# A change to a kernel

A Trainium2 kernel in raw Bass. Each change is traced through the code before it is run; then its result is given, and at the end why.

## The inputs

From the reference program:

~~~python
kernel_name = 'mk_xattn_seq_d1_seqx_r2_aae670'
_drawn_inputs = setup_inputs
def setup_inputs(seed: int=0):
    np.random.seed(seed)
    _w = jnp.asarray
    def _rec_inputs():
        import jax
        import jax.numpy as jnp
        _rk = jax.random.key(seed)
        x = -0.000125 + 0.9999 * jax.random.normal(jax.random.fold_in(_rk, 1), (8, 100, 1024), jnp.float32)
        _lenS = 100 - jax.random.randint(jax.random.fold_in(_rk, 7), (8,), 0, max(1, 100 // 4) + 1, jnp.int32)
        _lenS2 = 722 - jax.random.randint(jax.random.fold_in(_rk, 8), (8,), 0, max(1, 722 // 4) + 1, jnp.int32)
        _ctx_1024P = jax.random.normal(jax.random.fold_in(_rk, 11), (8, 16, 512), jnp.float32)
        _ctx_1024c = jax.random.dirichlet(jax.random.fold_in(_rk, 511), 0.3 * jnp.ones((16,), jnp.float32), (8, 722))
        _ctx_1024t = jnp.einsum('bsk,bkd->bsd', _ctx_1024c, _ctx_1024P)
        _ctx_1024t = _ctx_1024t * jax.lax.rsqrt(jnp.mean(jnp.square(_ctx_1024t)) + 1e-12) * 0.953939
        ctx_1024 = 4.13588e-05 + 0.999923 * (_ctx_1024t + 0.3 * jax.random.normal(jax.random.fold_in(_rk, 611), (8, 722, 512), jnp.float32))
        return (x, ctx_1024)
    x, ctx_1024 = _rec_inputs()
    def _L0_xattn_setup():
        import jax, jax.numpy as jnp
        import numpy as np
        EPS = 1e-06
        def _rmsnorm(x, w):
            var = jnp.mean(jnp.square(x), axis=-1, keepdims=True)
            return x * jax.lax.rsqrt(var + EPS) * w
        key = jax.random.key(seed)
        ks = jax.random.split(key, 6)
        B, N, M = (4, 2048, 1024)
        d_model, memory_dim = (1024, 512)
        hidden_states = jax.random.normal(ks[0], (B, N, d_model), dtype=jnp.float32)
        memory = jax.random.normal(ks[1], (B, M, memory_dim), dtype=jnp.float32)
        W_mem = jax.random.normal(ks[2], (d_model, memory_dim), dtype=jnp.float32) / np.sqrt(memory_dim)
        W_gate = jax.random.normal(ks[3], (d_model, 2 * d_model), dtype=jnp.float32) / np.sqrt(2 * d_model)
        b_gate = jax.random.normal(ks[4], (d_model,), dtype=jnp.float32) * 0.01
        norm_w = jnp.ones((d_model,), dtype=jnp.float32)
        return {'hidden_states': hidden_states, 'memory': memory, 'W_mem': W_mem, 'W_gate': W_gate, 'b_gate': b_gate, 'norm_w': norm_w}
    _L0_xattn_all = _L0_xattn_setup()
    _L0_xattn_in = {k: v for k, v in _L0_xattn_all.items() if k in ('W_mem', 'W_gate', 'b_gate', 'norm_w')}
    del _L0_xattn_all
    return {'x': x, 'ctx_1024': ctx_1024, 'L0_xattn_W_mem': _L0_xattn_in['W_mem'], 'L0_xattn_W_gate': _L0_xattn_in['W_gate'], 'L0_xattn_b_gate': _L0_xattn_in['b_gate'], 'L0_xattn_norm_w': _L0_xattn_in['norm_w']}
def setup_inputs(seed=0):
    import zlib
    import numpy as np
    out = dict(_drawn_inputs(seed))
    spreads = {'L0_xattn_norm_w': (1.0, 0.2)}
    factors = {'L0_xattn_b_gate': 50.344}
    for name, (base, spread) in spreads.items():
        noise = np.random.default_rng([zlib.crc32(name.encode()), seed]).standard_normal(out[name].shape)
        drawn = base * np.exp(spread * noise) if base else spread * noise
        out[name] = jnp.asarray(drawn.astype(out[name].dtype))
    for name, factor in factors.items():
        out[name] = (out[name] * factor).astype(out[name].dtype)
    return out
~~~

## The kernel

This version passes the check below. Parts that the changes do not touch are left out, as marked.

~~~python
from contextlib import ExitStack
import concourse.bass as bass
from concourse import mybir
B, N, D = 8, 100, 1024
M, C = 722, 512
P = 128
R = B * N
H = R // 2
KD, KC = D // P, C // P
MT = M // P
ML = M - MT * P
MH = M // 2
# ... lines 13 to 34 stand in the diff
    with top:
        def sb(scope, name, shape, dt=F32):
            return scope.enter_context(nc.sbuf_tensor(name, shape, dt))
        def sem(name):
            return top.enter_context(nc.semaphore(name))
        act_hi = sb(top, "act_hi", [P, KD, R], F32R)
        act_lo = sb(top, "act_lo", [P, KD, R], F32R)
        q_hi = sb(top, "q_hi", [P, KC, R], F32R)
        q_lo = sb(top, "q_lo", [P, KC, R], F32R)
        acc = sb(top, "acc", [P, KD, R])
        w_stage = sb(top, "w_stage", [P, 2, WB])
        w_hi = [sb(top, f"w_hi{i}", [P, WB], F32R) for i in range(2)]
        w_lo = [sb(top, f"w_lo{i}", [P, WB], F32R) for i in range(2)]
        ident = sb(top, "ident", [P, P])
        bias_t = sb(top, "bias_t", [P, KD])
        norm_t = sb(top, "norm_t", [P, KD])
        table_probe = sb(top, "table_probe", [P, 1])
# ... lines 52 to 69 left out
        mc = sb(top, "mc", [P, KD, R])
        x_again = sb(top, "x_again", [P, KD, R])
        gate = sb(top, "gate", [P, 2, BANK])
# ... lines 73 to 98 stand in the diff
        cn_in = [sem(f"cn_in{s}") for s in range(2)]
        const_in = sem("const_in")
        xa_in = sem("xa_in")
        stored = sem("stored")
        x_hi_done, x_lo_done = sem("x_hi_done"), sem("x_lo_done")
        w_hi_done, w_lo_done = sem("w_hi_done"), sem("w_lo_done")
        first_hi_done, first_lo_done = sem("first_hi_done"), sem("first_lo_done")
# ... lines 106 to 111 left out
        w_used = sem("w_used")
# ... lines 113 to 117 left out
        mc_made = sem("mc_made")
        gate_made = sem("gate_made")
        mean_made = sem("mean_made")
# ... lines 121 to 127 left out
        gx_saved = sem("gx_saved")
        mc_saved = sem("mc_saved")
        gate_summed = sem("gate_summed")
        gate_done = sem("gate_done")
        gated, fused = sem("gated"), sem("fused")
# ... lines 133 to 152 stand in the diff
            def load_x(k):
                sp.dma_start(acc[:, k, :], xT[k * P:(k + 1) * P, :]).then_inc(x_in[k], 16)
            def load_w(j, src, slot):
                if not isinstance(j, int) or j >= 2:
                    sp.wait_ge(w_lo_done, j - 1)
                sp.dma_start(w_stage[:, slot, :], src).then_inc(w_in[slot], 16)
# ... lines 159 to 165 left out
            def load_ctx(b, first=False):
# ... lines 167 to 170 left out
                if not first:
                    sp.wait_ge(cn_lo_done, 2 * b)
# ... lines 173 to 176 left out
            sp.dma_start(acc[:, 0, 0:H], xT[0:P, 0:H]).then_inc(x_first_in, 16)
            for i in range(2):
                cols = slice(i * C // 2, (i + 1) * C // 2)
# ... lines 180 to 186 stand in the diff
            load_x(4)
            load_x(5)
            load_w(2, w_mem[2], 0)
# ... lines 190 to 194 left out
            sp.dma_start(bias_t[:, :], b_gate).then_inc(const_in, 16)
# ... lines 196 to 211 left out
            load_w(J_MC + 3, w_mem_t[3], 1)
            load_w(J_G2, w_gate_mc[0], 0)
            sp.wait_ge(mc_made, 1)
# ... lines 215 to 223 stand in the diff
                (wh, wl), done = weight, None
                for wgt, part in ((wh, 0), (wh, 1), (wl, 0)):
                    for h, o in enumerate(outs):
                        done = nc.tensor.matmul(o, wgt, stream[h][part],
                                                start=first and wgt is wh and part == 0,
                                                stop=last and wgt is wl)
                return done
            def w_tile(slot, i):
                return w_hi[slot][:, i * P:(i + 1) * P], w_lo[slot][:, i * P:(i + 1) * P]
            def halves(hi, lo, k):
                return [(hi[:, k, h * H:(h + 1) * H], lo[:, k, h * H:(h + 1) * H]) for h in range(2)]
            pe.wait_ge(idle_work_set, 1)
            for _ in range(WARM_UP):
                nc.tensor.matmul(bank(7, P), idle_work[:, :], idle_work[:, :], start=True, stop=True)
# ... lines 238 to 253 stand in the diff
                    for c in range(KC):
                        done = three([bank(c, H), bank(c + 4, H)], w_tile(k // 2 % 2, k % 2 * 4 + c),
                                     halves(act_hi, act_lo, k), False, False)
                else:
                    for h in range(2):
                        for c in range(KC):
                            done = three([bank(c + 4 * h, H)], w_tile(k // 2 % 2, k % 2 * 4 + c),
                                         halves(act_hi, act_lo, k)[h:h + 1], False, True)
                            if (h, c) != (1, KC - 1):
# ... lines 263 to 277 stand in the diff
                    pe.wait_ge(w_lo_done, J_GX + 1 + b)
                    fill(0)
                pe.wait_ge(ct_lo_done, 2 * b + 2)
                pe.wait_ge(qb_copied, 2 * b + 2)
                for h in range(2):
                    at = h * (MH - 1)
                    for k in range(KC):
                        for lhs, rhs, part in ((qb_hi, ct_hi, 0), (qb_hi, ct_lo, 1), (qb_lo, ct_hi, 2)):
                            done = nc.tensor.matmul(bank(h, MH + 1, N), lhs[:, k, :],
# ... lines 287 to 302 left out
                for t in range(MT + 1):
                    if t in (0, 3):
                        pe.wait_ge(cn_lo_done, 2 * b + 1 + t // 3)
                    rows = P if t < MT else ML
                    for lhs, rhs, part in ((pt_hi, cn_hi, 0), (pt_hi, cn_lo, 1), (pt_lo, cn_hi, 2)):
                        done = nc.tensor.matmul(bank(PCB, C, N), lhs[0:rows, t, :], rhs[0:rows, t, :],
                                                start=t == 0 and part == 0, stop=t == MT and part == 2)
                done.then_inc(pc_made, 1)
                fill(3)
                pe.wait_ge(pc_scaled, b + 1)
                for c in range(KC):
                    done = nc.tensor.transpose(bank(PTB5, N, P, c * N), pc[:, c * P:(c + 1) * P],
                                               ident[0:N, 0:N])
                done.then_inc(pcT_made, 1)
            pe.wait_ge(consts_set, 1)
            pe.wait_ge(q_lo_done, KC)
# ... lines 319 to 327 stand in the diff
                    if free:
                        pe.wait_ge(mc_saved, 2 * q + u - 1)
                    for k in range(KC):
                        done = three([bank(2 * u, H), bank(2 * u + 1, H)], w_tile(slot, u * KC + k),
                                     halves(q_hi, q_lo, k), k == 0, k == KC - 1)
                    done.then_inc(mc_made, 1)
            pe.wait_ge(w_lo_done, J_MC + 1)
            for h in range(2):
                pe.wait_ge(at_lo_done, B // 2 if h == 0 else B)
                for k in range(KC):
                    done = three([bank(h, H)], w_tile(0, k), [halves(q_hi, q_lo, k)[h]], k == 0, k == KC - 1)
            done.then_inc(mc_made, 1)
            pe.wait_ge(gx_saved, 2 * B)
            mc_block(0, 0, False, first_tile=1)
            mc_block(1, 1, True)
# ... lines 343 to 398 stand in the diff
                act.wait_ge(w_in[slot], 8 * (j - slot) + 16)
                if free is not None:
                    act.wait_ge(*free)
                elif not isinstance(j, int) or j >= 2:
                    act.wait_ge(w_used, j - 1)
                home = slot if home is None else home
                nc.scalar.activation(w_hi[home][:, :], w_stage[:, slot, :], ACT.Copy).then_inc(w_hi_done, 1)
            def split_x(k):
                act.wait_ge(x_in[k], 16)
                nc.scalar.activation(act_hi[:, k, :], acc[:, k, :], ACT.Copy).then_inc(x_hi_done, 1)
# ... lines 409 to 415 left out
            def split_ctx(b, part):
# ... lines 417 to 421 left out
                else:
                    act.wait_ge(cn_in[1], 32 * b + 32)
                    nc.scalar.activation(cn_hi[:, 3:MT, :], cn_stage[:, 3:MT, :], ACT.Copy)
                    nc.scalar.activation(cn_hi[0:ML, MT, :], cn_stage[0:ML, MT, :],
                                         ACT.Copy).then_inc(cn_hi_done, 1)
            act.wait_ge(x_first_in, 16)
            nc.scalar.activation(act_hi[:, 0, 0:H], acc[:, 0, 0:H], ACT.Copy).then_inc(first_hi_done, 1)
            for i in range(2):
                cols = slice(i * C // 2, (i + 1) * C // 2)
                act.wait_ge(w_first_in[i], 16)
                nc.scalar.activation(w_hi[0][:, cols], w_stage[:, 0, cols], ACT.Copy).then_inc(first_hi_done, 1)
            act.wait_ge(x_in[0], 16)
# ... lines 434 to 440 stand in the diff
            split_x(4)
            split_w(2, 0)
            split_x(5)
# ... lines 444 to 465 left out
            def save_gate(b):
                nc.scalar.activation(acc[:, bass.ds(b, 1), 0:H].rearrange("p k r -> p (k r)"), bank(GXB, H),
                                     ACT.Copy).then_inc(gx_saved, 1)
            def step(b, slot, more):
                act.wait_ge(neg_top_set, b + 1)
                nc.scalar.activation(probs[:, :].rearrange("p (h m) -> p h m", h=2), scores, ACT.Exp,
                                     bias=neg_top[:, :], scale=float(D) ** -0.5,
                                     accum_out=row_sum[:, :]).then_inc(exp_done, 1)
                split_w(J_GX + 1 + b, 1 - slot)
                if not isinstance(b, int) or b > 0:
                    split_ctx(b, 1)
                if more:
                    copy_q(b + 1)
                act.wait_ge(probsT_made, b + 1)
                nc.scalar.activation(pt_hi[:, 0:MT, :], bank(PTB, MT * N).rearrange("p (t n) -> p t n", n=N),
                                     ACT.Copy)
                nc.scalar.activation(pt_hi[0:ML, MT, :], bank(PTB5, N, ML, KC * N), ACT.Copy).then_inc(pt_hi_done, 1)
                if more:
                    split_ctxT(b + 1)
                act.wait_ge(pc_made, b + 1)
                act.wait_ge(inv_set, b + 1)
                nc.scalar.activation(pc[:, :], bank(PCB, C, N), ACT.Copy,
                                     scale=row_inv[:, :]).then_inc(pc_scaled, 1)
                act.wait_ge(pcT_made, b + 1)
                if more:
                    save_gate(b)
                nc.scalar.activation(q_hi[:, :, bass.ds(b * N, N)],
                                     bank(PTB5, KC * N).rearrange("p (c n) -> p c n", n=N),
# ... lines 494 to 500 stand in the diff
            step(1, 1, True)
            with act.Fori(1, B // 2 - 1) as i:
                step(2 * i, 0, True)
# ... lines 504 to 509 left out
            def mc_tile(k, u):
                act.wait_ge(mc_made, k + 1)
                src = ps[:, 2 * u * BANK:(2 * u + 2) * BANK].rearrange("p (h m) -> p h m", h=2)[:, :, 0:H]
                nc.scalar.activation(act_hi[:, bass.ds(k, 1), :].rearrange("p k (h r) -> p (k h) r", h=2), src,
                                     ACT.Copy)
# ... lines 515 to 526 stand in the diff
                mc_tile(2 * q + 1, 1)
                if q < 2:
                    split_w(J_MC + 2 + q, q, (mc_made, 2 * q + 2))
# ... lines 530 to 572 stand in the diff
                return nc.vector.tensor_tensor(out, whole, hi.bitcast(F32), ALU.subtract)
            def split_w(j, slot, home=None):
                dve.wait_ge(w_hi_done, j + 1)
                home = slot if home is None else home
                minus(w_lo[home][:, :], w_stage[:, slot, :], w_hi[home][:, :]).then_inc(w_lo_done, 1)
            def split_x(k):
                dve.wait_ge(x_hi_done, k + 1)
                minus(act_lo[:, k, :], acc[:, k, :], act_hi[:, k, :]).then_inc(x_lo_done, 1)
# ... lines 581 to 585 left out
            def split_ctx(b, part):
# ... lines 587 to 589 left out
                else:
                    minus(cn_lo[:, 3:MT, :], cn_stage[:, 3:MT, :], cn_hi[:, 3:MT, :])
                    minus(cn_lo[0:ML, MT, :], cn_stage[0:ML, MT, :], cn_hi[0:ML, MT, :]).then_inc(cn_lo_done, 1)
            nc.vector.memset(idle_work[:, :], 0.0).then_inc(idle_work_set, 1)
            dve.wait_ge(first_hi_done, 1)
            minus(act_lo[:, 0, 0:H], acc[:, 0, 0:H], act_hi[:, 0, 0:H]).then_inc(first_lo_done, 1)
            for i in range(2):
                cols = slice(i * C // 2, (i + 1) * C // 2)
                dve.wait_ge(first_hi_done, i + 2)
                minus(w_lo[0][:, cols], w_stage[:, 0, cols], w_hi[0][:, cols]).then_inc(first_lo_done, 1)
            dve.wait_ge(x_hi_done, 1)
# ... lines 601 to 607 stand in the diff
            split_x(4)
            split_w(2, 0)
            split_x(5)
# ... lines 611 to 628 left out
            def save_gate(b):
                dve.wait_ge(w_used, J_GX + 1 + b)
                nc.vector.tensor_copy(acc[:, bass.ds(b, 1), H:R].rearrange("p k r -> p (k r)"),
                                      bank(GXB + 1, H)).then_inc(gx_saved, 1)
            def step(b, slot, more):
                for h in range(2):
                    dve.wait_ge(scores_made, 2 * b + h + 1)
                    nc.vector.reduce_max(top_score[:, h:h + 1], bank(h, MH + 1, N), AX.X).then_inc(top_found, 1)
                dve.wait_ge(top_found, 2 * b + 2)
                nc.vector.tensor_scalar(neg_top[:, :], top_score[:, 0:1], top_score[:, 1:2],
                                        -float(D) ** -0.5, ALU.max, ALU.mult).then_inc(neg_top_set, 1)
                if more:
                    copy_q(b + 1)
                split_w(J_GX + 1 + b, 1 - slot)
                dve.wait_ge(exp_done, b + 1)
                nc.vector.reciprocal(row_inv[:, :], row_sum[:, :]).then_inc(inv_set, 1)
                dve.wait_ge(pt_hi_done, b + 1)
                minus(pt_lo[:, 0:MT, :], bank(PTB, MT * N).rearrange("p (t n) -> p t n", n=N), pt_hi[:, 0:MT, :])
                minus(pt_lo[0:ML, MT, :], bank(PTB5, N, ML, KC * N), pt_hi[0:ML, MT, :]).then_inc(pt_lo_done, 1)
                if not isinstance(b, int) or b > 0:
                    split_ctx(b, 1)
                if more:
                    split_ctxT(b + 1)
                if more:
                    save_gate(b)
                dve.wait_ge(at_hi_done, b + 1)
# ... lines 655 to 661 stand in the diff
            step(1, 1, True)
            with dve.Fori(1, B // 2 - 1) as i:
                step(2 * i, 0, True)
# ... lines 665 to 668 left out
            dve.wait_ge(mc_made, 1)
            nc.vector.memset(mean_w[:, :], 1.0 / D).then_inc(mean_w_set, 1)
# ... lines 671 to 677 stand in the diff
                    .then_inc(mc_lo_done, 1)
            def split_gate_w(t):
                split_w(J_G2 + t, t % 2, W_HOME[t])
            for q in range(KD // 2):
                mc_tile(2 * q, 0)
                mc_tile(2 * q + 1, 1)
                if q < 2:
# ... lines 685 to 724 stand in the diff
                    split_gate_w(SPLIT_AT[n])
                gate_times(n)
                if n > 0:
                    sum_squares(n - 1)
                fuse(n)
            sum_squares(END0)
# ... lines 731 to 784 stand in the diff
    from concourse.bass_utils import run_bass_kernel_spmd
    x, ctx, wm, wg = (np.asarray(a) for a in (x, ctx_1024, L0_xattn_W_mem, L0_xattn_W_gate))
    wg = wg.reshape(KD, P, 2, KD, P).transpose(2, 0, 4, 3, 1)
    arrays = {
# ... lines 789 to 797 left out
    }
    arrays = {k: np.ascontiguousarray(v) for k, v in arrays.items()}
# ... lines 800 to 806 stand in the diff
~~~

## The check

Each version is built for the chip and then run in the instruction-level simulator with its race detector on. The run must end, and the outputs must be finite and agree with the reference within bounds. A version can fail by a data race, a semaphore race, a deadlock, NaN or inf, wrong values, a read of memory that it has not written, or a refusal by the build. The simulator fills memory that was never written with NaN and refuses most reads of bytes that still belong to an earlier tile.

## Change 1, to the kernel above

~~~diff
--- before.py
+++ after.py
@@ -13,22 +13,20 @@
 BANK = 512
 WB = KD * P
 EPS = 1e-6
-WARM_UP = 34
-PARTS = ((0, 512), (512, 800))
-CHUNKS = ((4, 128), (3, 96))
-SP_STORES = ((0, 0, 2), (0, 2, 4), (0, 4, 6), (0, 6, 8), (1, 0, 2), (1, 4, 6))
-ACT_STORES = ((1, 2, 4), (1, 6, 8))
+WARM_UP = 27
+FIRST, CHUNK = 512, 96
+ROWS2, LATE = (R - FIRST) // CHUNK, R - CHUNK
 J_MEM = 0
 J_GX = J_MEM + KD // 2
 J_MC = J_GX + KD
 J_G2 = J_MC + KD // 2
-BOTH = 3
-STEPS = [(t, g) for t in range(BOTH) for g in range(2)] + [(t, g) for g in range(2) for t in range(BOTH, KD)]
+STEPS = [(0, 0, FIRST), (0, FIRST, R)] + [(t, 0, FIRST) for t in range(1, KD)] \
+    + [(t, FIRST, R) for t in range(1, KD - 1)] + [(KD - 1, FIRST, LATE), (KD - 1, LATE, R)]
 LAST = len(STEPS) - 1
-W_HOME = (2, 0, 1, 3, 4, 5, 2, 0)
-SPLIT_AT = {0: 2, 2: 3, 4: 4, 6: 5, 7: 6, 8: 7}
-END0 = STEPS.index((KD - 1, 0))
-def build(nc, xT, ctxT, ctxN, w_mem, w_gate_x, w_mem_t, w_gate_mc, b_gate, norm_w, outT):
+END0 = STEPS.index((KD - 1, 0, FIRST))
+W_HOME = (2, 6, 0, 3, 4, 5, 1, 2)
+SPLIT_AT = {n: n + 2 for n in range(KD - 2)}
+def build(nc, xT, ctxT, ctxN, w_mem, w_gate_x, w_mem_t, w_gate_mc, b_gate, norm_w, outT, out_rows):
     F32, F32R = mybir.dt.float32, mybir.dt.float32r
     ALU, ACT, AX = mybir.AluOpType, mybir.ActivationFunctionType, mybir.AxisListType
     top = ExitStack()
@@ -73,26 +71,33 @@
         square = sb(top, "square", [P, 2, BANK])
         square_sum = sb(top, "square_sum", [P, R])
         mean_w = sb(top, "mean_w", [P, 1])
-        eps_t = sb(top, "eps_t", [P, 1])
         ones = sb(top, "ones", [P, P])
-        minus_half = sb(top, "minus_half", [P, 4])
-        rms = [sb(top, f"rms{g}", [rows, n]) for g, (n, rows) in enumerate(CHUNKS)]
-        rms_diag = [sb(top, f"rms_diag{g}", [rows, n, rows]) for g, (n, rows) in enumerate(CHUNKS)]
+        minus_half = sb(top, "minus_half", [P, FIRST // P])
+        rms = sb(top, "rms", [P, FIRST // P])
+        rms_late = sb(top, "rms_late", [CHUNK, ROWS2])
+        rms_diag = sb(top, "rms_diag", [P, FIRST // P, P])
         w_hi.append(sb(top, "w_hi2", [P, WB], F32R))
         w_lo.append(sb(top, "w_lo2", [P, WB], F32R))
         q_flat = [a.rearrange("p k r -> p (k r)") for a in (q_hi, q_lo)]
         for i in range(3):
             w_hi.append(q_flat[0][:, i * WB:(i + 1) * WB])
             w_lo.append(q_flat[1][:, i * WB:(i + 1) * WB])
+        w_hi.append(sb(top, "w_hi3", [P, WB], F32R))
+        w_lo.append(sb(top, "w_lo3", [P, WB], F32R))
+        row_out = x_again.rearrange("p k r -> p (k r)")[0:CHUNK, 0:ROWS2 * D]
         ps = top.enter_context(nc.psum_tensor("ps", [P, 8 * BANK], F32))
         def bank(i, cols, rows=P, at=0):
             return ps[0:rows, i * BANK + at:i * BANK + at + cols]
         scores = ps[0:N, 0:2 * (BANK + 1)].rearrange("p (h m) -> p h m", h=2)[:, :, 0:MH]
         GXB, PTB, PTB5, PCB = 2, 4, 5, 6
-        G2B, RIB = 4, (7, 0)
-        def mean_at(g, i):
-            return bank(6, 1, P, i) if g == 0 else bank(1 + i, 1, CHUNKS[1][1])
+        G2B, RIB, GLB = 4, 3, 7
+        def late_mean(i, n=1):
+            return bank(6, n, CHUNK, 8 + i) if i < ROWS2 - 1 else bank(7, n, CHUNK)
+        def gate_bank(n):
+            r0, r1 = STEPS[n][1:]
+            return bank(G2B + n % 2, r1 - r0) if n < LAST else bank(GLB, r1 - r0, P, r0 - FIRST)
         x_in = [sem(f"x_in{k}") for k in range(KD)]
+        x_second_in, second_hi_done, second_lo_done = sem("x_second_in"), sem("second_hi_done"), sem("second_lo_done")
         x_first_in, w_first_in = sem("x_first_in"), [sem(f"w_first_in{i}") for i in range(2)]
         w_in = [sem(f"w_in{s}") for s in range(2)]
         ct_in = [sem(f"ct_in{s}") for s in range(2)]
@@ -133,20 +138,19 @@
         squared, weighted = sem("squared"), sem("weighted")
         summed = sem("summed")
         mean_copied = sem("mean_copied")
-        rooted = sem("rooted")
+        rooted, late_rooted = sem("rooted"), sem("late_rooted")
         diag_done = sem("diag_done")
         inv_made = sem("inv_made")
         mean_w_set = sem("mean_w_set")
-        out_done = [sem(f"out_done{g}") for g in range(2)]
-        std_set, last_squared = sem("std_set"), sem("last_squared")
+        late_mean_made = sem("late_mean_made")
+        late_squared = sem("late_squared")
+        turned = sem("turned")
+        out_done = sem("out_done")
+        row_left, row_right = sem("row_left"), sem("row_right")
         ct_rows = ctxT.rearrange("b c m -> (b c) m")
         cn_rows = ctxN.rearrange("b m c -> (b m) c")
         wgx_rows = w_gate_x.rearrange("t p n -> (t p) n")
         out_v = outT.rearrange("(k p) r -> p k r", p=P)
-        def store(eng, g, k, k_end):
-            rows = slice(*PARTS[g])
-            eng.wait_ge(out_done[g], k_end)
-            eng.dma_start(out_v[:, k:k_end, rows], acc[:, k:k_end, rows]).then_inc(stored, 16)
         block = top.enter_context(nc.Block())
         @block.sync
         def _(sp):
@@ -180,7 +184,8 @@
                 sp.dma_start(w_stage[:, 0, cols], w_mem[0][:, cols]).then_inc(w_first_in[i], 16)
             sp.dma_start(acc[:, 0, H:R], xT[0:P, H:R]).then_inc(x_in[0], 16)
             sp.dma_start(w_stage[:, 0, C:WB], w_mem[0][:, C:WB]).then_inc(w_in[0], 16)
-            load_x(1)
+            sp.dma_start(acc[:, 1, 0:H], xT[P:2 * P, 0:H]).then_inc(x_second_in, 16)
+            sp.dma_start(acc[:, 1, H:R], xT[P:2 * P, H:R]).then_inc(x_in[1], 16)
             load_x(2)
             load_w(1, w_mem[1], 1)
             load_x(3)
@@ -215,9 +220,15 @@
             sp.dma_start(x_again[:, :, :], xT.rearrange("(k p) r -> p k r", p=P)).then_inc(xa_in, 16)
             for t in range(1, KD):
                 load_w(J_G2 + t, w_gate_mc[t], t % 2)
-            for args in SP_STORES:
-                store(sp, *args)
-            sp.wait_ge(stored, 16 * len(SP_STORES + ACT_STORES))
+            for k in range(0, KD, 2):
+                sp.wait_ge(out_done, k + 2)
+                sp.dma_start(out_v[:, k:k + 2, :], acc[:, k:k + 2, 0:FIRST]).then_inc(stored, 16)
+            for i in range(ROWS2):
+                sp.wait_ge(row_left, i + 1)
+                sp.wait_ge(row_right, i + 1)
+                sp.dma_start(out_rows[i * CHUNK:(i + 1) * CHUNK, :],
+                             row_out[:, i * D:(i + 1) * D]).then_inc(stored, 16)
+            sp.wait_ge(stored, 16 * (KD // 2 + ROWS2))
         @block.tensor
         def _(pe):
             def three(outs, weight, stream, first, last):
@@ -238,16 +249,32 @@
             for k in range(KD):
                 last_k = k == KD - 1
                 if k == 0:
-                    for h in range(2):
-                        if h == 1:
-                            pe.wait_ge(x_lo_done, 1)
-                        for c in range(KC):
-                            if h == 0 and c % 2 == 0:
-                                pe.wait_ge(first_lo_done, 2 + c // 2)
-                            three([bank(c + 4 * h, H)], w_tile(0, c), halves(act_hi, act_lo, 0)[h:h + 1],
-                                  True, False)
+                    (xh, xl), pairs = halves(act_hi, act_lo, 0)[0], [(c, w_tile(0, c)) for c in range(KC)]
+                    for first in (0, 2):
+                        pe.wait_ge(first_hi_done, 2 + first // 2)
+                        for c, (wh, _) in pairs[first:first + 2]:
+                            nc.tensor.matmul(bank(c, H), wh, xh, start=True, stop=False)
+                        pe.wait_ge(first_lo_done, 1)
+                        for c, (wh, _) in pairs[first:first + 2]:
+                            nc.tensor.matmul(bank(c, H), wh, xl, start=False, stop=False)
+                        pe.wait_ge(first_lo_done, 2 + first // 2)
+                        for c, (_, wl) in pairs[first:first + 2]:
+                            nc.tensor.matmul(bank(c, H), wl, xh, start=False, stop=False)
+                    pe.wait_ge(x_lo_done, 1)
+                    for c in range(KC):
+                        three([bank(c + 4, H)], w_tile(0, c), halves(act_hi, act_lo, 0)[1:], True, False)
                     continue
-                if k == 1 or k % 2 == 0:
+                if k == 1:
+                    pe.wait_ge(w_lo_done, 1)
+                    pe.wait_ge(second_lo_done, 1)
+                    for c in range(KC):
+                        three([bank(c, H)], w_tile(0, KC + c), halves(act_hi, act_lo, 1)[:1], False, False)
+                    pe.wait_ge(x_lo_done, 2)
+                    for c in range(KC):
+                        done = three([bank(c + 4, H)], w_tile(0, KC + c), halves(act_hi, act_lo, 1)[1:], False, False)
+                    done.then_inc(w_used, 1)
+                    continue
+                if k % 2 == 0:
                     pe.wait_ge(w_lo_done, k // 2 + 1)
                 pe.wait_ge(x_lo_done, k + 1)
                 if not last_k:
@@ -263,15 +290,19 @@
                                 done.then_inc(q_made, 1)
                 if k % 2 == 1:
                     done.then_inc(w_used, 1)
-            def gate_x(slot, k0, k1):
+            def gate_x(slot, k0, k1, keep):
                 for k in range(k0, k1):
-                    last = three([bank(GXB, H), bank(GXB + 1, H)], w_tile(slot, k),
-                                 halves(act_hi, act_lo, k), k == 0, k == KD - 1)
+                    if keep:
+                        outs = [bank(GXB, FIRST), bank(GLB, R - FIRST)]
+                        stream = [(act_hi[:, k, r0:r1], act_lo[:, k, r0:r1]) for r0, r1 in ((0, FIRST), (FIRST, R))]
+                    else:
+                        outs, stream = [bank(GXB, H), bank(GXB + 1, H)], halves(act_hi, act_lo, k)
+                    last = three(outs, w_tile(slot, k), stream, k == 0, k == KD - 1)
                 return last
-            def step(b, slot, cuts):
+            def step(b, slot, cuts, keep=False):
                 def fill(i):
                     if cuts[i] < cuts[i + 1]:
-                        last = gate_x(slot, cuts[i], cuts[i + 1])
+                        last = gate_x(slot, cuts[i], cuts[i + 1], keep)
                         if cuts[i + 1] == KD:
                             last.then_inc(w_used, 1)
                 if cuts[1] > 0:
@@ -319,9 +350,11 @@
             step(0, 0, (0, 2, 5, 7, KD))
             CUTS = (0, 0, 4, 7, KD)
             step(1, 1, CUTS)
-            with pe.Fori(1, B // 2) as i:
+            with pe.Fori(1, B // 2 - 1) as i:
                 step(2 * i, 0, CUTS)
                 step(2 * i + 1, 1, CUTS)
+            step(B - 2, 0, CUTS)
+            step(B - 1, 1, CUTS, keep=True)
             def mc_block(q, slot, free, first_tile=0):
                 pe.wait_ge(w_lo_done, J_MC + 1 + q)
                 for u in range(first_tile, 2):
@@ -343,56 +376,62 @@
             mc_block(2, 0, True)
             mc_block(3, 1, True)
             def gate_mc(n, after=None, work=None):
-                t, g = STEPS[n]
-                r0, r1 = PARTS[g]
+                t, r0, r1 = STEPS[n]
                 pe.wait_ge(w_lo_done, J_G2 + 1 + t)
-                if n >= 2:
+                if 2 <= n < LAST:
                     pe.wait_ge(gate_summed, n - 1)
-                o = bank(G2B + n % 2, r1 - r0)
                 for k in range(KD):
                     if n == 0:
                         pe.wait_ge(mc_lo_done, k + 1)
-                    done = three([o], w_tile(W_HOME[t], k), [(act_hi[:, k, r0:r1], act_lo[:, k, r0:r1])],
-                                 k == 0, k == KD - 1)
+                    done = three([gate_bank(n)], w_tile(W_HOME[t], k), [(act_hi[:, k, r0:r1], act_lo[:, k, r0:r1])],
+                                 k == 0 and n < LAST, k == KD - 1)
                     if k == after:
                         work()
                 done.then_inc(gate_made, 1)
-            def mean_0():
+            def mean_first():
                 pe.wait_ge(summed, END0 + 1)
-                for i in range(CHUNKS[0][0]):
-                    done = nc.tensor.matmul(mean_at(0, i), square_sum[:, i * P:(i + 1) * P], mean_w[:, :],
+                for i in range(FIRST // P):
+                    done = nc.tensor.matmul(bank(6, 1, P, i), square_sum[:, i * P:(i + 1) * P], mean_w[:, :],
                                             start=True, stop=True)
                 done.then_inc(mean_made, 1)
-            def mean_1_most():
-                pe.wait_ge(summed, LAST)
-                n, rows = CHUNKS[1]
-                for i in range(n):
-                    at = PARTS[1][0] + i * rows
-                    nc.tensor.matmul(mean_at(1, i), square_sum[:, at:at + rows], mean_w[:, :],
-                                     start=True, stop=False)
-            def mean_1_rest():
-                pe.wait_ge(last_squared, 1)
-                n, rows = CHUNKS[1]
-                for i in range(n):
-                    done = nc.tensor.matmul(mean_at(1, i), square[:, LAST % 2, i * rows:(i + 1) * rows],
-                                            mean_w[:, :], start=False, stop=True)
-                done.then_inc(mean_made, 1)
-            def inverse(g):
-                n, rows = CHUNKS[g]
-                pe.wait_ge(diag_done, CHUNKS[0][0] + g * CHUNKS[1][0])
-                for i in range(n):
-                    done = nc.tensor.matmul(bank(RIB[g], rows, P, i * rows), ones[0:rows, :], rms_diag[g][:, i, :],
+            def inverse():
+                pe.wait_ge(diag_done, FIRST // P)
+                for i in range(FIRST // P):
+                    done = nc.tensor.matmul(bank(RIB, P, P, i * P), ones[:, :], rms_diag[:, i, :],
                                             start=True, stop=True)
                 done.then_inc(inv_made, 1)
+            def late_sums(i):
+                at = FIRST + i * CHUNK
+                return square_sum[:, at:at + CHUNK]
+            def turn(i):
+                def columns(t0, t1):
+                    for t in range(t0, t1):
+                        at = FIRST + i * CHUNK
+                        done = nc.tensor.transpose(bank(2 * i + t // 4, P, CHUNK, t % 4 * P), acc[:, t, at:at + CHUNK],
+                                                   ident[:, :])
+                    return done
+                pe.wait_ge(weighted, LAST - 1)
+                columns(0, KD - 1)
+                pe.wait_ge(weighted, LAST + (i == ROWS2 - 1))
+                columns(KD - 1, KD).then_inc(turned, 1)
             for n in range(END0 + 2):
                 gate_mc(n)
-            gate_mc(END0 + 2, 4, mean_0)
-            gate_mc(END0 + 3)
-            gate_mc(END0 + 4, 1, lambda: inverse(0))
-            gate_mc(END0 + 5)
-            mean_1_most()
-            mean_1_rest()
-            inverse(1)
+            gate_mc(END0 + 2, 4, mean_first)
+            gate_mc(END0 + 3, 4, inverse)
+            for n in range(END0 + 4, LAST + 1):
+                gate_mc(n)
+            pe.wait_ge(summed, LAST)
+            for i in range(ROWS2 - 1):
+                done = nc.tensor.matmul(late_mean(i), late_sums(i), mean_w[:, :], start=True, stop=True)
+            done.then_inc(late_mean_made, 1)
+            turn(0)
+            pe.wait_ge(late_squared, 1)
+            nc.tensor.matmul(late_mean(ROWS2 - 1), late_sums(ROWS2 - 1), mean_w[:, :], start=True, stop=False)
+            nc.tensor.matmul(late_mean(ROWS2 - 1), square[:, LAST % 2, 0:CHUNK], mean_w[:, :],
+                             start=False, stop=True).then_inc(late_mean_made, 1)
+            pe.wait_ge(out_done, KD)
+            turn(1)
+            turn(2)
         @block.scalar
         def _(act):
             def split_w(j, slot, free=None, home=None):
@@ -434,7 +473,10 @@
             nc.scalar.activation(act_hi[:, 0, H:R], acc[:, 0, H:R], ACT.Copy).then_inc(x_hi_done, 1)
             act.wait_ge(w_in[0], 16)
             nc.scalar.activation(w_hi[0][:, C:WB], w_stage[:, 0, C:WB], ACT.Copy).then_inc(w_hi_done, 1)
-            split_x(1)
+            act.wait_ge(x_second_in, 16)
+            nc.scalar.activation(act_hi[:, 1, 0:H], acc[:, 1, 0:H], ACT.Copy).then_inc(second_hi_done, 1)
+            act.wait_ge(x_in[1], 16)
+            nc.scalar.activation(act_hi[:, 1, H:R], acc[:, 1, H:R], ACT.Copy).then_inc(x_hi_done, 1)
             split_x(2)
             split_w(1, 1)
             split_x(3)
@@ -494,7 +536,7 @@
                                      ACT.Copy).then_inc(at_hi_done, 1)
                 if not more:
                     act.wait_ge(w_used, J_GX + 1 + b)
-                    save_gate(b)
+                    nc.scalar.activation(acc[:, b, 0:FIRST], bank(GXB, FIRST), ACT.Copy).then_inc(gx_saved, 1)
                 if more:
                     split_ctx(b + 1, 0)
             step(0, 0, True)
@@ -515,12 +557,12 @@
                 nc.scalar.activation(mc[:, bass.ds(k, 1), :].rearrange("p k (h r) -> p (k h) r", h=2), src,
                                      ACT.Copy).then_inc(mc_saved, 1)
             def split_gate_w(t):
-                if t < 3:
-                    free = (mc_made, (1, 6, KD)[t])
-                elif t < 6:
-                    free = (mc_made, KD)
+                if t < 2:
+                    free = (mc_made, 1)
+                elif t < 7:
+                    free = (mc_made, 6 if t == 2 else KD)
                 else:
-                    free = (gate_made, 2 * (t - 6) + 2)
+                    free = (gate_made, 2)
                 split_w(J_G2 + t, t % 2, free, W_HOME[t])
             for q in range(KD // 2):
                 mc_tile(2 * q, 0)
@@ -530,43 +572,43 @@
                 else:
                     split_gate_w(q - 2)
             def sigmoid(n):
-                t, g = STEPS[n]
-                act.wait_ge(gate_summed, n + 1)
-                part = gate[:, n % 2, 0:PARTS[g][1] - PARTS[g][0]]
-                nc.scalar.activation(part, part, ACT.Sigmoid, bias=bias_t[:, t:t + 1]).then_inc(gate_done, 1)
+                t, r0, r1 = STEPS[n]
+                part = gate[:, n % 2, 0:r1 - r0]
+                if n < LAST:
+                    act.wait_ge(gate_summed, n + 1)
+                else:
+                    act.wait_ge(gate_made, n + 1)
+                nc.scalar.activation(part, part if n < LAST else gate_bank(n), ACT.Sigmoid,
+                                     bias=bias_t[:, t:t + 1]).then_inc(gate_done, 1)
             def weigh(n):
-                t, g = STEPS[n]
-                rows = acc[:, t, slice(*PARTS[g])]
-                nc.scalar.activation(rows, rows, ACT.Copy, scale=norm_t[:, t:t + 1]).then_inc(weighted, 1)
+                t, r0, r1 = STEPS[n]
+                nc.scalar.activation(acc[:, t, r0:r1], acc[:, t, r0:r1], ACT.Copy,
+                                     scale=norm_t[:, t:t + 1]).then_inc(weighted, 1)
             def finish(n):
-                t, g = STEPS[n]
+                t, r0, r1 = STEPS[n]
                 act.wait_ge(fused, n + 1)
                 if n >= 2:
                     act.wait_ge(summed, n - 1)
-                nc.scalar.activation(square[:, n % 2, 0:PARTS[g][1] - PARTS[g][0]], acc[:, t, slice(*PARTS[g])],
-                                     ACT.Square).then_inc(squared, 1)
+                nc.scalar.activation(square[:, n % 2, 0:r1 - r0], acc[:, t, r0:r1], ACT.Square).then_inc(squared, 1)
                 act.wait_ge(squared, n + 1)
                 weigh(n)
             for n in range(LAST + 1):
                 if n in SPLIT_AT:
                     split_gate_w(SPLIT_AT[n])
-                if n in (END0 + 1, LAST):
+                if n == END0 + 1 or n >= LAST - 1:
                     finish(n - 1)
                     sigmoid(n)
                 else:
                     sigmoid(n)
                     if n > 0:
                         finish(n - 1)
-            act.wait_ge(mean_w_set, 5)
-            nc.scalar.activation(table_probe[:, :], mean_w[:, :], ACT.Sqrt)
-            act.wait_ge(mean_made, 2)
-            n, rows = CHUNKS[1]
-            means = ps[0:rows, BANK:(1 + n) * BANK].rearrange("p (i m) -> p i m", i=n)[:, :, 0]
-            nc.scalar.activation(rms[1][:, :], means, ACT.Sqrt, bias=eps_t[0:rows, :]).then_inc(std_set, 1)
-            act.wait_ge(last_squared, 1)
+            act.wait_ge(late_squared, 1)
             weigh(LAST)
-            for args in ACT_STORES:
-                store(act, *args)
+            for i in range(ROWS2):
+                act.wait_ge(late_rooted, min(i // (ROWS2 - 1), 1) + 1)
+                act.wait_ge(turned, i + 1)
+                nc.scalar.activation(row_out[:, i * D:i * D + BANK], bank(2 * i, BANK, CHUNK), ACT.Copy,
+                                     scale=rms_late[:, i:i + 1]).then_inc(row_left, 1)
         @block.vector
         def _(dve):
             def minus(out, whole, hi):
@@ -601,7 +643,10 @@
             minus(act_lo[:, 0, H:R], acc[:, 0, H:R], act_hi[:, 0, H:R]).then_inc(x_lo_done, 1)
             dve.wait_ge(w_hi_done, 1)
             minus(w_lo[0][:, C:WB], w_stage[:, 0, C:WB], w_hi[0][:, C:WB]).then_inc(w_lo_done, 1)
-            split_x(1)
+            dve.wait_ge(second_hi_done, 1)
+            minus(act_lo[:, 1, 0:H], acc[:, 1, 0:H], act_hi[:, 1, 0:H]).then_inc(second_lo_done, 1)
+            dve.wait_ge(x_hi_done, 2)
+            minus(act_lo[:, 1, H:R], acc[:, 1, H:R], act_hi[:, 1, H:R]).then_inc(x_lo_done, 1)
             split_x(2)
             split_w(1, 1)
             split_x(3)
@@ -655,7 +700,8 @@
                 minus(q_lo[:, :, bass.ds(b * N, N)], bank(PTB5, KC * N).rearrange("p (c n) -> p c n", n=N),
                       q_hi[:, :, bass.ds(b * N, N)]).then_inc(at_lo_done, 1)
                 if not more:
-                    save_gate(b)
+                    dve.wait_ge(w_used, J_GX + 1 + b)
+                    nc.vector.tensor_copy(acc[:, b, FIRST:LATE], bank(GLB, LATE - FIRST)).then_inc(gx_saved, 1)
                 if more:
                     split_ctx(b + 1, 0)
             step(0, 0, True)
@@ -671,7 +717,6 @@
             nc.vector.memset(ones[:, :], 1.0).then_inc(mean_w_set, 1)
             nc.vector.memset(minus_half[:, :], -0.5).then_inc(mean_w_set, 1)
             nc.vector.memset(square_sum[:, :], 0.0).then_inc(mean_w_set, 1)
-            nc.vector.memset(eps_t[:, :], EPS).then_inc(mean_w_set, 1)
             def mc_tile(k, u):
                 dve.wait_ge(mc_saved, k + 1)
                 minus(*(a[:, bass.ds(k, 1), :].rearrange("p k r -> p (k r)") for a in (act_lo, mc, act_hi)))\
@@ -685,40 +730,41 @@
                     split_w(J_MC + 2 + q, q)
                 else:
                     split_gate_w(q - 2)
-            dve.wait_ge(mean_w_set, 5)
+            dve.wait_ge(mean_w_set, 4)
             dve.wait_ge(xa_in, 16)
             def sum_squares(n):
-                rows = square_sum[:, slice(*PARTS[STEPS[n][1]])]
+                rows = square_sum[:, slice(*STEPS[n][1:])]
                 dve.wait_ge(squared, n + 1)
                 if n > 0:
                     dve.wait_ge(summed, n)
                 nc.vector.tensor_tensor(rows, rows, square[:, n % 2, 0:rows.shape[1]], ALU.add).then_inc(summed, 1)
             def gate_sum(n):
-                t, g = STEPS[n]
-                rows = acc[:, t, slice(*PARTS[g])]
+                t, r0, r1 = STEPS[n]
                 dve.wait_ge(gate_made, n + 1)
-                nc.vector.tensor_tensor(gate[:, n % 2, 0:rows.shape[1]], bank(G2B + n % 2, rows.shape[1]), rows,
+                nc.vector.tensor_tensor(gate[:, n % 2, 0:r1 - r0], gate_bank(n), acc[:, t, r0:r1],
                                         ALU.add).then_inc(gate_summed, 1)
             def gate_times(n):
-                t, g = STEPS[n]
-                rows = mc[:, t, slice(*PARTS[g])]
-                part = gate[:, n % 2, 0:rows.shape[1]]
+                t, r0, r1 = STEPS[n]
+                part = gate[:, n % 2, 0:r1 - r0]
                 dve.wait_ge(gate_done, n + 1)
-                nc.vector.tensor_tensor(part, part, rows, ALU.mult).then_inc(gated, 1)
+                nc.vector.tensor_tensor(part, part, mc[:, t, r0:r1], ALU.mult).then_inc(gated, 1)
             def fuse(n):
-                t, g = STEPS[n]
-                rows, xa_rows = (a[:, t, slice(*PARTS[g])] for a in (acc, x_again))
+                t, r0, r1 = STEPS[n]
                 dve.wait_ge(gated, n + 1)
-                nc.vector.tensor_tensor(rows, gate[:, n % 2, 0:rows.shape[1]], xa_rows, ALU.add).then_inc(fused, 1)
-            def diagonals(g):
-                n, rows = CHUNKS[g]
-                for i in range(n):
-                    nc.vector.tensor_scalar(rms_diag[g][:, i, :], ident[0:rows, 0:rows], rms[g][:, i:i + 1], None,
+                nc.vector.tensor_tensor(acc[:, t, r0:r1], gate[:, n % 2, 0:r1 - r0], x_again[:, t, r0:r1],
+                                        ALU.add).then_inc(fused, 1)
+            def late_mean_plus_eps(late, first, n):
+                dve.wait_ge(late_mean_made, late + 1)
+                nc.vector.tensor_scalar(rms_late[:, first:first + n], late_mean(first, n), EPS, None,
+                                        ALU.add).then_inc(mean_copied, 1)
+            def diagonals():
+                dve.wait_ge(rooted, 1)
+                for i in range(FIRST // P):
+                    nc.vector.tensor_scalar(rms_diag[:, i, :], ident[:, :], rms[:, i:i + 1], None,
                                             ALU.mult).then_inc(diag_done, 1)
-            def output(k, n_tiles, g):
-                rows = acc[:, k:k + n_tiles, slice(*PARTS[g])]
-                inv = bank(RIB[g], rows.shape[2]).rearrange("p (o r) -> p o r", o=1).to_broadcast(rows.shape)
-                nc.vector.tensor_tensor(rows, rows, inv, ALU.mult).then_inc(out_done[g], n_tiles)
+            def output(k):
+                rows = acc[:, k, 0:FIRST]
+                nc.vector.tensor_tensor(rows, rows, bank(RIB, FIRST), ALU.mult).then_inc(out_done, 1)
             for n in range(END0 + 1):
                 gate_sum(n)
                 if n in SPLIT_AT:
@@ -731,54 +777,53 @@
             gate_sum(END0 + 1)
             gate_times(END0 + 1)
             fuse(END0 + 1)
+            dve.wait_ge(mean_made, 1)
+            nc.vector.tensor_scalar(rms[:, :], bank(6, FIRST // P), EPS, None, ALU.add).then_inc(mean_copied, 1)
+            sum_squares(END0 + 1)
+            diagonals()
             gate_sum(END0 + 2)
-            dve.wait_ge(mean_made, 1)
-            nc.vector.tensor_scalar(rms[0][:, :], bank(6, CHUNKS[0][0]), EPS, None, ALU.add).then_inc(mean_copied, 1)
             gate_times(END0 + 2)
-            sum_squares(END0 + 1)
             fuse(END0 + 2)
-            gate_sum(END0 + 3)
-            gate_times(END0 + 3)
-            sum_squares(END0 + 2)
-            fuse(END0 + 3)
-            dve.wait_ge(rooted, 1)
-            diagonals(0)
-            gate_sum(END0 + 4)
-            gate_times(END0 + 4)
-            sum_squares(END0 + 3)
-            fuse(END0 + 4)
-            dve.wait_ge(weighted, END0 + 1)
-            dve.wait_ge(inv_made, 1)
-            for k in range(3):
-                output(k, 1, 0)
-            sum_squares(END0 + 4)
-            gate_sum(LAST)
-            output(3, 1, 0)
+            done = 0
+            for n in range(END0 + 3, LAST):
+                gate_sum(n)
+                sum_squares(n - 1)
+                gate_times(n)
+                fuse(n)
+                if n == END0 + 3:
+                    dve.wait_ge(weighted, END0 + 1)
+                    dve.wait_ge(inv_made, 1)
+                if n == LAST - 1:
+                    sum_squares(n)
+                while done < min(KD, 2 * (n - END0 - 2)):
+                    output(done)
+                    done += 1
             gate_times(LAST)
+            late_mean_plus_eps(0, 0, ROWS2 - 1)
             fuse(LAST)
+            part = acc[:, KD - 1, LATE:R]
             dve.wait_ge(fused, LAST + 1)
-            part = acc[:, STEPS[LAST][0], slice(*PARTS[1])]
-            nc.vector.tensor_tensor(square[:, LAST % 2, 0:part.shape[1]], part, part,
-                                    ALU.mult).then_inc(last_squared, 1)
-            output(4, 1, 0)
-            output(5, 1, 0)
-            dve.wait_ge(std_set, 1)
-            nc.vector.reciprocal(rms[1][:, :], rms[1][:, :]).then_inc(rooted, 1)
-            dve.wait_ge(rooted, 2)
-            diagonals(1)
-            output(6, 2, 0)
-            dve.wait_ge(weighted, LAST + 1)
-            dve.wait_ge(inv_made, 2)
-            for k in range(0, KD, 2):
-                output(k, 2, 1)
+            nc.vector.tensor_tensor(square[:, LAST % 2, 0:CHUNK], part, part, ALU.mult).then_inc(late_squared, 1)
+            for i in range(ROWS2):
+                if i == ROWS2 - 1:
+                    late_mean_plus_eps(1, i, 1)
+                dve.wait_ge(late_rooted, min(i // (ROWS2 - 1), 1) + 1)
+                dve.wait_ge(turned, i + 1)
+                nc.vector.tensor_scalar(row_out[:, i * D + BANK:(i + 1) * D], bank(2 * i + 1, BANK, CHUNK),
+                                        rms_late[:, i:i + 1], None, ALU.mult).then_inc(row_right, 1)
         @block.gpsimd
         def _(pool):
             nc.gpsimd.memset(ident[:, :], 0.0).then_inc(ident_zeroed, 1)
             pool.wait_ge(ident_zeroed, 1)
             nc.gpsimd.affine_select(out=ident[:, :], in_=ident[:, :], compare_op=ALU.not_equal, fill=1.0,
                                     base=0, pattern=[[-1, P]], channel_multiplier=1).then_inc(consts_set, 1)
+            pool.wait_ge(mean_w_set, 4)
             pool.wait_ge(mean_copied, 1)
-            nc.gpsimd.tensor_tensor(rms[0][:, :], rms[0][:, :], minus_half[:, :], ALU.pow).then_inc(rooted, 1)
+            nc.gpsimd.tensor_tensor(rms[:, :], rms[:, :], minus_half[:, :], ALU.pow).then_inc(rooted, 1)
+            for late, first, n in ((0, 0, ROWS2 - 1), (1, ROWS2 - 1, 1)):
+                pool.wait_ge(mean_copied, late + 2)
+                part = rms_late[:, first:first + n]
+                nc.gpsimd.tensor_tensor(part, part, minus_half[0:CHUNK, 0:n], ALU.pow).then_inc(late_rooted, 1)
 def kernel(x, ctx_1024, L0_xattn_W_mem, L0_xattn_W_gate, L0_xattn_b_gate, L0_xattn_norm_w):
     import numpy as np
     import concourse.bacc as bacc
@@ -800,7 +845,8 @@
     nc = bacc.Bacc("TRN2", target_bir_lowering=False, num_devices=1)
     args = [nc.dram_tensor(k, v.shape, mybir.dt.from_np(v.dtype), kind="ExternalInput").ap()
             for k, v in arrays.items()]
-    out = nc.dram_tensor("outT", (D, R), mybir.dt.float32, kind="ExternalOutput").ap()
-    build(nc, *args, out)
-    got = run_bass_kernel_spmd(nc, [arrays], core_ids=[0]).results[0]["outT"]
-    return np.ascontiguousarray(got.T).reshape(B, N, D)
+    out = nc.dram_tensor("outT", (D, FIRST), mybir.dt.float32, kind="ExternalOutput").ap()
+    out_rows = nc.dram_tensor("out_rows", (R - FIRST, D), mybir.dt.float32, kind="ExternalOutput").ap()
+    build(nc, *args, out, out_rows)
+    got = run_bass_kernel_spmd(nc, [arrays], core_ids=[0]).results[0]
+    return np.concatenate([got["outT"].T, got["out_rows"]]).reshape(B, N, D)
~~~

### Trace

1. The diff, in order.
- Constants: FIRST=512, CHUNK=96, ROWS2=3, LATE=704; new `STEPS`, `W_HOME`, `SPLIT_AT`.
- Buffers: `eps_t` goes, `rms` and `rms_diag` change, `rms_late`, `w_hi3` and `w_lo3` arrive, `row_out` views `x_again`. Banks: RIB=3, GLB=7, `late_mean` in 6 and 7, `gate_bank`.
- Semaphores: `x_second_in`, `second_hi_done`, `second_lo_done`, `late_rooted`, `late_mean_made`, `late_squared`, `turned`, `row_left`, `row_right`, one `out_done`.
- SP: x tile 1 in two halves; new stores.
- PE: k=0 and k=1 rewritten, `keep` on the last step, new gate, mean, inverse and transpose order.
- ACT: tile 1 in halves, last save, `split_gate_w`, `sigmoid`, `finish` placement, row scaling.
- DVE: tile 1 in halves, last save, reordered tail.
- Pool: `rms` pow and two late pows. Host: two outputs joined.

2. Indices. `STEPS` has (0,0,512) at 0, (0,512,800) at 1, t=1..7 of the first part at 2..8, t=1..6 of the second at 9..14, (7,512,704) at 15 and (7,704,800) at 16. So END0=8 and LAST=16. `SPLIT_AT` is {0:2, 1:3, 2:4, 3:5, 4:6, 5:7}.

3. Space, visible late set, in bytes per partition: act 51200, q 25600, acc 25600, stage 8192, w0 and w1 16384, small tensors 580, mc and x_again 51200, gate 4096, square 4096, square_sum 3200, mean_w and ones 516, minus_half, rms and rms_late 44, rms_diag 2048, w2 8192, w3 8192. That is 209140. Usable space is about 208 KiB, or 212992. Some declarations are left out, so the full total cannot be formed; the printed part fits.

4. Start of the product. Is the first half ready when `w_tile(0, c)` is read? `first_hi_done` is 1 after x, then 2 and 3 after the weight halves; PE waits for 2, then 3. The low parts wait for `first_lo_done` 1, then 2 and 3. Half 1 waits for `x_lo_done` 1. For k=1, `w_lo_done` 1 covers columns C:WB, `second_lo_done` 1 covers half 0 and `x_lo_done` 2 half 1. `w_used` is still incremented once for k=1. These counts agree with the writers.

5. The last gate_x with `keep`. It writes bank 2 (512 columns) and bank 7 (288 columns), each within one bank. ACT saves 0:512 and DVE saves 512:704 after `w_used` 12; two `gx_saved` increments bring it to 16, as PE's `gx_saved, 2 * B` requires. Columns 192:288 of bank 7 stay. Does a `start=True` clear their bits before step 16? Printed PE writes meanwhile use banks 0-3 (mc), 4/5 (gate), 6 (mean) and 3 (inverse). The last gate step starts with `k == 0 and n < LAST` false, hence it adds. The Trainium skill's PSUM page says bits are cleared per bank, and no printed clear hits bank 7 in between.

6. Weight homes. t=0 goes to 2 and t=1 to the new 6 after `mc_made` 1. t=2 goes to 0 after `mc_made` 6, which is the end of mc_block 2, the last reader of slot 0 there. t=3,4,5 and 6 wait for 8. t=7 reuses home 2 after `gate_made` 2, which is both parts of t=0. All last readers precede the writes.

7. Gate pipeline, first part. For n=0: DVE `gate_sum(0)` gives `gate_summed` 1, ACT has split t=2 and runs `sigmoid(0)`, DVE multiplies and fuses. For n=5: `gate_sum(5)` gives 6, then DVE splits t=7 after ACT's split; ACT runs `sigmoid(5)`, then `finish(4)`; DVE `gate_times(5)`, `sum_squares(4)`, `fuse(5)`. `finish(4)` needs `fused` 5 and `summed` 3, both already issued. For n=8: `sum_squares(7)`, `fuse(8)` makes `fused` 9. This runs.

8. Crossing at n=9. DVE issues `sum_squares(8)`, waiting for `squared` 9. On ACT, n=9 satisfies `n == END0 + 1`, so `finish(8)` comes first; it waits for `fused` 9 and `summed` 7 and makes `squared` 9. DVE then issues `gate_sum(9)`, so `gate_summed` is 10; ACT `sigmoid(9)` needs 10 and passes. `gate_times(9)` and `fuse(9)` follow: `fused` is 10.

9. DVE next waits for `mean_made` 1. PE `gate_mc(10)` waits for `gate_summed` 9, has it, and runs `mean_first` after k=4, needing `summed` 9, which is present. So DVE copies the mean plus eps and Pool can root it. The next DVE line is `sum_squares(END0 + 1)`, whose `dve.wait_ge(squared, n + 1)` asks for 10.

10. Who brings `squared` to 10? Only `finish` increments it, and nine calls (0..8) have run; `finish(9)` is needed. ACT is at n=10. Is that inside `n == END0 + 1 or n >= LAST - 1`? 10 is neither 9 nor at least 15, so the else branch runs `sigmoid(n)` first and `finish(n - 1)` after it.

11. `sigmoid(10)` has n < LAST and waits `gate_summed, n + 1`, which is 11. The eleventh increment comes from `gate_sum(END0 + 2)`. In the new DVE order this stands after `sum_squares(END0 + 1)` and `diagonals()`. DVE therefore waits for `squared` 10 before it can give `gate_summed` 11, while ACT waits for `gate_summed` 11 before it can give `squared` 10.

12. Could another engine break the circle? PE can finish `gate_mc(10)`, then `gate_mc(11)` waits for `gate_summed` 10, is allowed to run, and calls `inverse`, which waits for `diag_done` 4 from the blocked DVE. Pool increments only `rooted`, `late_rooted` and its constants. Neither touches `squared` or `gate_summed`. The removed order had `gate_sum(END0 + 2)` ahead of `sum_squares(END0 + 1)`, which satisfied `sigmoid(END0 + 2)`. The wait of each engine blocks its own stream, so the cycle stands on every schedule.

13. Remaining tail, briefly. `mean_w_set` 4 matches the four remaining memsets. `turn(i)` uses banks 2i and 2i+1; `turn(1)` touches bank 3 only after `out_done` 8, when the outputs have read RIB. Bank 7 gets `late_mean(2)` after `late_squared` 1, which follows the step 16 sigmoid through `fused`. At n=15 and 16 ACT runs `finish` first, which fits DVE's `sum_squares(n)` at LAST-1. Apart from the `mean_w_set` count, none of this is reached.

14. Weighing. No earlier fault follows from the printed lines: the initial split, the kept bank 7 partial and the homes all close by their waits. The DVE/ACT cycle at n=10 is certain, independent of timing. The forecast is that the run stops with DVE on `squared` >= 10 and ACT on `gate_summed` >= 11.

Verdict before the run: it deadlocks (chance of passing: 3 in 100).

### Result

The version deadlocked.

~~~text
DeadlockException: Deadlock detected!
simulate(): machine quiescent with 42 timeline(s) still parked — deadlock:
  core 0 I-1701: parked on SemWait { wait: SyncWait { sync_type: semaphore, id: 170, ant_name: Some("diag_done"), wait_mode: sem_ge_imm, wait_value: Some(4), wait_reg: None }, receive_overhead_ns: 29 }
  core 0 I-2292: parked on SemWait { wait: SyncWait { sync_type: semaphore, id: 160, ant_name: Some("gate_summed"), wait_mode: sem_ge_imm, wait_value: Some(11), wait_reg: None }, receive_overhead_ns: 8 }
  core 0 I-238: parked on SemWait { wait: SyncWait { sync_type: semaphore, id: 176, ant_name: Some("out_done"), wait_mode: sem_ge_imm
~~~

## Why change 1 failed

Another version passed the same check. Against the failing version:

~~~diff
--- before.py
+++ after.py
@@ -231,13 +231,13 @@
             sp.wait_ge(stored, 16 * (KD // 2 + ROWS2))
         @block.tensor
         def _(pe):
-            def three(outs, weight, stream, first, last):
+            def three(outs, weight, stream, first, last, onto=False):
                 (wh, wl), done = weight, None
                 for wgt, part in ((wh, 0), (wh, 1), (wl, 0)):
                     for h, o in enumerate(outs):
                         done = nc.tensor.matmul(o, wgt, stream[h][part],
                                                 start=first and wgt is wh and part == 0,
-                                                stop=last and wgt is wl)
+                                                stop=last and wgt is wl, skip_group_check=onto)
                 return done
             def w_tile(slot, i):
                 return w_hi[slot][:, i * P:(i + 1) * P], w_lo[slot][:, i * P:(i + 1) * P]
@@ -384,7 +384,7 @@
                     if n == 0:
                         pe.wait_ge(mc_lo_done, k + 1)
                     done = three([gate_bank(n)], w_tile(W_HOME[t], k), [(act_hi[:, k, r0:r1], act_lo[:, k, r0:r1])],
-                                 k == 0 and n < LAST, k == KD - 1)
+                                 k == 0 and n < LAST, k == KD - 1, onto=n == LAST)
                     if k == after:
                         work()
                 done.then_inc(gate_made, 1)
@@ -779,9 +779,9 @@
             fuse(END0 + 1)
             dve.wait_ge(mean_made, 1)
             nc.vector.tensor_scalar(rms[:, :], bank(6, FIRST // P), EPS, None, ALU.add).then_inc(mean_copied, 1)
-            sum_squares(END0 + 1)
             diagonals()
             gate_sum(END0 + 2)
+            sum_squares(END0 + 1)
             gate_times(END0 + 2)
             fuse(END0 + 2)
             done = 0
~~~

The rule, from the code, is that each engine's stream stops at an unmet wait. With END0 = 8, DVE calls `sum_squares(END0 + 1)` before `gate_sum(END0 + 2)`, so it waits for `squared` 10 while `gate_summed` is 10. ACT at n = 10 takes the else branch of `if n == END0 + 1 or n >= LAST - 1:`. `sigmoid(10)` waits for `gate_summed` 11, and only afterwards would `finish(9)` make `squared` 10. Neither count can come.

The message shows the ACT side: I-2292 parked on `gate_summed` 11. I-1701 on `diag_done` 4 is likely PE in `inverse`, since `diagonals()` stands behind the blocked DVE line. I-238 on `out_done` is likely SP's store, a consequence. The printed part of the message shows no park on `squared`; that side comes from the code.

The third hunk moves `sum_squares(END0 + 1)` below `gate_sum(END0 + 2)`. `gate_summed` reaches 11, `sigmoid(10)` and `finish(9)` run, and `squared` reaches 10. This cures the cycle rather than silencing the deadlock report. The first two hunks only set `skip_group_check` on the matmuls of step n = LAST and change no wait, so they play no part in the cycle.

A chip would hang as well: the cycle does not depend on timing, and the Trainium skill's page on debugging hangs lists an unsatisfiable set of semaphore waits as a usual cause.

The trace in hindsight. The forecast was right. Steps 9 to 11 decided it, and the real cause was reached. `squared` stands at 9 after nine calls of `finish`, and 10 is neither 9 nor at least 15, so `sigmoid(10)` goes first. Step 12's `diag_done` 4 and step 11's `gate_summed` 11 both appear in the message.

Step 14 is imprecise in one place: "the kept bank 7 partial and the homes all close by their waits". That holds for the homes, by step 6. Step 5 had closed the partial by the written bits and the absence of a clearing write, with no wait, and the trace never asked whether a matmul with `start=False` onto a group already closed by `stop` is accepted. The passing version sets `skip_group_check` on exactly those matmuls, so a group check there is likely. The result does not settle that doubt, because the run stopped before step LAST = 16.

Step 3 left the full space total open because of the left-out declarations; the simulation started, so the build found space.

To carry over. When calls are reordered in one engine's stream around a two-step pipeline, write out the neighbour engine's order at that exact index, including which branch it takes, and check that each awaited count is issued before the wait that its producer depends on.
